# A change to a kernel

A Trainium2 kernel in Tile for eight cores. Each change is traced through the code before it is run; then its result is given, and at the end why.

## The inputs

From the reference program:

~~~python
kernel_name = 'mk_macaron_d1_jaxref_r8_a52be8'
_drawn_inputs = setup_float32
def setup_float32(seed: int=0):
    np.random.seed(seed)
    _w = jnp.asarray
    def _L0_attn_setup():
        import jax, jax.numpy as jnp
        import numpy as np
        E = 256
        H = 3
        key = jax.random.key(0)
        ks = jax.random.split(key, 6)
        B, N = (4, 256)
        x = jax.random.normal(ks[0], (B, N, E), dtype=jnp.float32)
        Wq = jax.random.normal(ks[1], (H, E, E), dtype=jnp.float32) * 0.02
        Wk = jax.random.normal(ks[2], (H, E, E), dtype=jnp.float32) * 0.02
        Wv = jax.random.normal(ks[3], (H, E, E), dtype=jnp.float32) * 0.02
        fc_w = jax.random.normal(ks[4], (E, E), dtype=jnp.float32) * 0.02
        fc_b = jax.random.normal(ks[5], (E,), dtype=jnp.float32) * 0.02
        return {'x': x, 'Wq': Wq, 'Wk': Wk, 'Wv': Wv, 'fc_w': fc_w, 'fc_b': fc_b}
    _L0_attn_in = _L0_attn_setup()
    def _L0_ffn_setup():
        import jax, jax.numpy as jnp
        import numpy as np
        B, S, H = (1, 128, 256)
        F = 128
        E = 16
        K = 2
        NS = 1
        ROUTE_SCALE = 1.0
        key = jax.random.key(0)
        ks = jax.random.split(key, 8)
        def w(k, shape, fan_in):
            return jax.random.normal(k, shape, jnp.float32) * fan_in ** (-0.5)
        return {'hidden_states': jax.random.normal(ks[0], (B, S, H), jnp.float32), 'gate_w': w(ks[1], (H, E), H), 'expert_bias': jnp.zeros((E,), jnp.float32), 'shared_gate_w': w(ks[2], (H, F * NS), H), 'shared_up_w': w(ks[3], (H, F * NS), H), 'shared_down_w': w(ks[4], (F * NS, H), F * NS), 'experts_gate_up': w(ks[5], (E, H, 2 * F), H), 'experts_down': w(ks[6], (E, F, H), F)}
    _L0_ffn_in = _L0_ffn_setup()
    _d = {'L0_attn_x': _L0_attn_in['x'], 'L0_attn_Wq': _L0_attn_in['Wq'], 'L0_attn_Wk': _L0_attn_in['Wk'], 'L0_attn_Wv': _L0_attn_in['Wv'], 'L0_attn_fc_w': _L0_attn_in['fc_w'], 'L0_attn_fc_b': _L0_attn_in['fc_b'], 'L0_ffn_gate_w': _L0_ffn_in['gate_w'], 'L0_ffn_expert_bias': _L0_ffn_in['expert_bias'], 'L0_ffn_shared_gate_w': _L0_ffn_in['shared_gate_w'], 'L0_ffn_shared_up_w': _L0_ffn_in['shared_up_w'], 'L0_ffn_shared_down_w': _L0_ffn_in['shared_down_w'], 'L0_ffn_experts_gate_up': _L0_ffn_in['experts_gate_up'], 'L0_ffn_experts_down': _L0_ffn_in['experts_down']}
    _x0 = _d['L0_attn_x']
    _d['L0_attn_x'] = jax.random.normal(jax.random.fold_in(jax.random.key(0), 1), (4, 512, 256), dtype=_x0.dtype)
    del _x0
    return _d
def setup_float32(seed=0):
    import zlib
    import numpy as np
    out = dict(_drawn_inputs(seed))
    spreads = {'L0_ffn_expert_bias': (0.0, 0.1)}
    factors = {'L0_attn_Wq': 8.0,
     'L0_attn_Wk': 8.0,
     'L0_attn_Wv': 6.719,
     'L0_attn_fc_w': 7.094,
     'L0_attn_fc_b': 4.942}
    for name, (base, spread) in spreads.items():
        noise = np.random.default_rng([zlib.crc32(name.encode()), seed]).standard_normal(out[name].shape)
        drawn = base * np.exp(spread * noise) if base else spread * noise
        out[name] = jnp.asarray(drawn.astype(out[name].dtype))
    for name, factor in factors.items():
        out[name] = (out[name] * factor).astype(out[name].dtype)
    return out
def setup_inputs():
    return {k: jnp.asarray(v).astype(jnp.bfloat16) for k, v in setup_float32(0).items()}
~~~

## The kernel

This version passes the check below.

~~~python
import concourse.bass as bass
import concourse.tile as tile
from concourse import mybir
from concourse.masks import make_identity
from concourse.libnrt import PhysicalAddress, logical_to_physical_core_id, get_dma_mask_from_physical
BF = mybir.dt.bfloat16
F32 = mybir.dt.float32
I32 = mybir.dt.int32
AF = mybir.ActivationFunctionType
ALU = mybir.AluOpType
AX = mybir.AxisListType
POOL = mybir.EngineType.Pool
SP = mybir.EngineType.SP
NE = 16
NH = 3
LN_SET = "natural_log_exp_and_others"
SILU_SET = "silu_and_others"
EXP_SET = "exp_and_others"
PR = {
    "cb1": [31.65, 63.48], "B": [-63.93], "u1": [9.75, 57.25], "wg": [-1.9], "dn": [-3.01], "ln2": [12.15, 55.87], "M": [83.68, -151.56],
    "Z": [85.94, 82.37], "Ze": [-164.71, -55.52], "S": [76.16, -3.24], "mx": [81.55, 36.13], "ex": [-64.43, 783.13], "rc": [87.56, 3.33],
    "V": [17.77, 1171.76], "vv": [97.18, 783.63], "AV": [3.16, -73.85], "ev": [-73.88, -59.58], "AVo": [1195.58, 136.22], "x2": [129.21, 101.67],
    "ln3": [21.65, 59.71], "rt2": [22.15, 20.88], "n1": [0, 0], "n2": [0, 0], "xt": [1157.03, 1196.08], "hw": [0.36], "he": [0.37], "hn": [0.07],
    "cb2": [-20.06, -8.79], "u2": [1197.97, 21.38],
    "ops": [], "fs": [150.0, 150.0], "dr": [0, 0],
}
LANES = (0x001F, 0x03E0, 0xFC00)
def input_shard_spec():
    return {
        "L0_attn_x": ("core_a", ("core_b", "hbm"), None),
        "L0_attn_Wk": (None, None, "core_b"),
        "L0_attn_Wq": (None, None, "hbm"),
        "L0_attn_Wv": (None, None, "core_b"),
        "L0_attn_fc_w": ("hbm", None),
    }
class Ps:
    def __init__(self, n=1):
        self.n, self.users, self.banks = n, [], None
        self.left, self.last = 0, 0.0
class Op:
    pass
class Scheduler:
    LAT = {"pe": 0.2, "act": 0.16, "dve": 0.14, "pool": 0.1}
    def __init__(self, nbanks):
        self.ops, self.nbanks = [], nbanks
    def op(self, eng, fn, deps=(), prio=0, alloc=(), ps=(), at=0.0):
        o = Op()
        o.alts, o.fn, o.prio, o.at = eng, fn, prio, at
        o.deps = [d if isinstance(d, tuple) else (d, 0.0) for d in deps if d is not None]
        o.alloc = list(alloc)
        o.start = None
        o.idx = len(self.ops)
        o.need = sum(p.n for p in o.alloc)
        o.psums = list(alloc) + list(ps)
        for p in o.psums:
            p.users.append(o)
            p.left += 1
        self.ops.append(o)
        return o
    def after(self, o, dep):
        o.deps.append((dep, 0.0))
    def solve(self):
        for o, d in zip(self.ops, PR["ops"]):
            o.prio += d
        for o in self.ops:
            o.wait = len(o.deps)
            o.outs = []
            o.at_eng = {}
        for o in self.ops:
            for d, x in o.deps:
                d.outs.append((o, x))
        live = [o for o in self.ops if o.wait == 0]
        free = {}
        bank = [(0.0, None)] * self.nbanks
        done = 0
        while done < len(self.ops):
            ts = []
            for t, p in bank:
                if p is None:
                    ts.append(t)
                elif p.left == 0:
                    ts.append(p.last + 0.2)
            ts.sort()
            cand, blocked = [], []
            for o in live:
                need = o.need
                best = None
                for eng, cost, *skew in o.alts:
                    s = max(o.at_eng.get(eng, o.at), free.get(eng, 0.0))
                    if need:
                        if len(ts) < need:
                            blocked.append((o.prio, s))
                            continue
                        if ts[need - 1] > s:
                            blocked.append((o.prio, s))
                            s = ts[need - 1]
                    if best is None or s + cost + sum(skew) < best[3] - 1e-9:
                        best = (s, eng, cost, s + cost + sum(skew))
                if best:
                    cand.append((best[0], o.prio, o.idx, o, best[1], best[2]))
            ok = [c for c in cand if not c[3].need or not any(p < c[1] and r <= c[0] for p, r in blocked)] or cand
            assert ok, "no instruction can be placed"
            t0 = min(c[0] for c in ok)
            first = min((c for c in ok if c[0] <= t0 + 1e-9), key=lambda c: (c[1], c[2]))
            s, _, _, o, eng, cost = min((c for c in ok if c[4] == first[4] and c[0] <= t0 + (0.2 if c[1] < 10 else 0.05)), key=lambda c: (c[1], c[2]))
            if eng == "pe" and s < 5.0:
                cost *= 1.6
            o.start, o.end, o.eng = s, s + cost, eng
            free[eng] = s + cost
            for p in o.alloc:
                p.banks = []
                for i in sorted(range(self.nbanks), key=lambda i: bank[i][0] if bank[i][1] is None else (bank[i][1].last + 0.2 if bank[i][1].left == 0 else 1e9)):
                    if len(p.banks) < p.n:
                        p.banks.append(i)
                        bank[i] = (s, p)
            for p in o.psums:
                p.left -= 1
                p.last = max(p.last, o.end)
            live.remove(o)
            done += 1
            for u, x in o.outs:
                u.wait -= 1
                for e, *_ in u.alts:
                    u.at_eng[e] = max(u.at_eng.get(e, u.at), o.end + x + (0.0 if eng == e == "pe" else self.LAT[eng]))
                if u.wait == 0:
                    live.append(u)
        self.ops.sort(key=lambda o: (o.start, o.idx))
        return self.ops
    def fill(self, eng, cost, fn, margin):
        held = [[] for _ in range(self.nbanks)]
        for o in self.ops:
            for p in o.alloc:
                for b in p.banks:
                    held[b].append((o.start - 0.3, max(u.end for u in p.users) + 0.3))
        mine = [o for o in self.ops if o.eng == eng]
        for a, b in zip(mine, mine[1:]):
            n = int((b.start - a.end - margin) / cost)
            free = [k for k in range(self.nbanks) if all(e <= a.end or s >= b.start for s, e in held[k])]
            for i in range(n if free else 0):
                o = Op()
                o.alts, o.prio, o.deps, o.alloc, o.idx, o.eng = [], 999, [], [], a.idx, eng
                o.start = a.end + i * cost
                o.end = o.start + cost
                o.fn = lambda g, k=free[-1]: fn(g, k)
                self.ops.append(o)
        self.ops.sort(key=lambda o: (o.start, o.idx))
def kernel(tc, ins, outs):
    nc = tc.nc
    out = outs[0]
    with (
        tc.sbuf_pool(name="sb", bufs=1) as sb,
        tc.psum_pool(name="pp", bufs=1) as pp,
        tc.manual_schedule(),
    ):
        n_tiles = [0]
        def T(shape, dt=BF, name="t"):
            n_tiles[0] += 1
            return sb.tile(shape, dt, name=f"{name}{n_tiles[0]}")
        banks = [pp.tile([128, 512], F32, name=f"b{i}") for i in range(8)]
        S = Scheduler(8)
        EN = {"pe": nc.tensor, "act": nc.scalar, "dve": nc.vector, "pool": nc.gpsimd}
        def view(p, i=0, dt=F32):
            ap = banks[p.banks[i]][:]
            return ap if dt == F32 else ap.bitcast(dt)
        arr = {}
        clock = [0.97, 0.6]
        def load(dst, src, key, kb):
            nc.sync.dma_start(out=dst, in_=src)
            clock[1] += 0.379
            clock[0] = max(clock[0], clock[1]) + kb / 330.0
            arr[key] = clock[0] + 0.95
        xs = T([128, 2, 256])
        gw = T([128, 2, NE])
        wq, wk, wv = (T([128, NH, 2, 128]) for _ in range(3))
        fcw = T([128, 256])
        gu_w = T([128, NE, 2, 256])
        dn_w = T([128, NE, 256])
        sg_w, su_w = T([128, 2, 128]), T([128, 2, 128])
        sd_w = T([128, 256])
        bias_bf = T([128, NE])
        fcb_bf = T([1, 256])
        for t in range(2):
            load(xs[:, t], ins["L0_attn_x"][t], ("x", t), 60)
        nc.scalar.preload_act_table_set(LN_SET)
        def load_gu(e, n):
            load(gu_w[:, e : e + n], ins["L0_ffn_experts_gate_up"][e : e + n].rearrange("e (p k) f -> p e k f", p=128), None, 131 * n)
            for q in range(n):
                arr["gu", e + q] = arr[None]
        def load_dn(e, n):
            load(dn_w[:, e : e + n], ins["L0_ffn_experts_down"][e : e + n].rearrange("e p f -> p e f"), None, 65.5 * n)
            for q in range(n):
                arr["dn", e + q] = arr[None]
        load_gu(0, 2)
        load(sg_w[:], ins["L0_ffn_shared_gate_w"][:, :].rearrange("(p k) f -> p k f", k=2), "sg", 65.5)
        load(gw[:], ins["L0_ffn_gate_w"][:, :].rearrange("(p k) e -> p k e", k=2), "gw", 37)
        load(su_w[:], ins["L0_ffn_shared_up_w"][:, :].rearrange("(p k) f -> p k f", k=2), "su", 65.5)
        load_gu(2, 2)
        load(bias_bf[:], ins["L0_ffn_expert_bias"][:].rearrange("(o e) -> o e", o=1).broadcast_to([128, NE]), "bias", 19)
        load_gu(4, 2)
        load(sd_w[:], ins["L0_ffn_shared_down_w"][:, :], "sd", 65.5)
        load_gu(6, 2)
        load_dn(0, 4)
        load_gu(8, 2)
        load_gu(10, 2)
        load_dn(4, 4)
        load_gu(12, 2)
        load_gu(14, 2)
        load_dn(8, 4)
        load_dn(12, 4)
        for name, w in (("wk", wk), ("wq", wq)):
            load(w[:], ins["L0_attn_W" + name[1]][:, :, :].rearrange("h (p k) e -> p h k e", k=2), name, 196)
        load(fcw[:], ins["L0_attn_fc_w"][:, :], "fcw", 65.5)
        load(wv[:], ins["L0_attn_Wv"][:, :, :].rearrange("h (p k) e -> p h k e", k=2), "wv", 196)
        load(fcb_bf[:], ins["L0_attn_fc_b"][:].rearrange("(o e) -> o e", o=1), "fcb", 8)
        ident = T([128, 128], name="ident")
        eps = T([128, 1], F32)
        ones = T([128, 128])
        warm = T([128, 256])
        nc.vector.memset(warm[:], 0.0)
        make_identity(nc, ident[:])
        nc.gpsimd.memset(eps[:], 1e-5)
        ident2 = T([128, 128], name="ident2")
        twos = T([1, 128])
        nc.gpsimd.memset(twos[:], 2.0)
        nc.gpsimd.tensor_scalar(ident2[:], ident[:], 2.0, None, op0=ALU.mult)
        nc.gpsimd.memset(ones[:], 1.0)
        gwh = T([128, 2, NE])
        c4 = T([128, 2, 2, 4, 32])
        tie = T([128, NE], F32)
        bias2, bias_half = T([128, 2, NE], F32), T([128, NE], F32)
        nc.gpsimd.memset(c4[:], 0.0)
        for e in range(NE):
            nc.gpsimd.memset(tie[:, e : e + 1], -e * 2.0**-22)
        o_gwh = S.op([("pool", 0.25)], lambda g: g.tensor_scalar(gwh[:], gw[:], 0.5, None, op0=ALU.mult), prio=0, at=arr["gw"] + 0.1)
        o_bias = [S.op([("pool", 0.17)], lambda g, t=t: g.tensor_tensor(bias2[:, t], tie[:], bias_bf[:], op=ALU.add), prio=1, at=arr["bias"] + 0.1) for t in range(2)]
        o_bh = S.op([("pool", 0.17)], lambda g: g.tensor_scalar(bias_half[:], bias2[:, 0], 0.5, None, op0=ALU.add), [o_bias[0]], prio=170)
        xg = [T([128, 4, 2, 128], name="xg") for t in range(2)]
        rcv = [T([128, 4, 256], name="rcv") for t in range(2)]
        mT = T([128, 2, 2, NH * 128], name="mT")
        bT = T([128, 2, 2, NH * 128], name="bT")
        gath = [T([128, 8, 256], name="gath") for t in range(2)]
        def dve(cost, fn, deps, prio, ps=(), at=0.0):
            return S.op([("dve", cost)], fn, deps, prio, ps=ps, at=at)
        def pol(fn, deps, prio, cost=0.12):
            return S.op([("pool", cost)], fn, deps, prio)
        def act(cost, fn, deps, prio, ps=(), at=0.0):
            return S.op([("act", cost)], fn, deps, prio, ps=ps, at=at)
        def pe(cols, fn, deps, prio, alloc=(), ps=(), at=0.0):
            return S.op([("pe", cols / 1950.0)], fn, deps, prio, alloc=alloc, ps=ps, at=at)
        def evac(dst, src, n, deps, prio, p, mul=None, engs="ad", bf=False):
            extra = 0.09 if mul is not None and not isinstance(mul, float) else 0.0
            alts = []
            if "a" in engs:
                alts.append(("act", 0.055 + n * 0.00083 + extra))
            if "d" in engs:
                alts.append(("dve", (0.065 + n * 0.00052) if bf and mul is None else 0.065 + n * 0.00104 + extra * 0.7, PR["he"][0]))
            def fn(g):
                if g is nc.scalar:
                    g.copy(dst, src()) if mul is None else g.mul(dst, src(), mul)
                else:
                    g.tensor_copy(dst, src()) if mul is None else g.tensor_scalar(dst, src(), mul, None, op0=ALU.mult)
            return S.op(alts, fn, deps, prio, ps=[p])
        def tpose(srcs, dst, deps, prio, engs="ad", at=0.0):
            p = Ps()
            n = len(srcs)
            def fn(g):
                for i, s in enumerate(srcs):
                    g.transpose(view(p, 0, BF)[:, 128 * i : 128 * i + 128], s, ident[:])
            o = pe(128 * n, fn, deps, prio, alloc=[p], at=at)
            return evac(dst, lambda: view(p, 0, BF)[:, 0 : 128 * n].rearrange("p (k n) -> p k n", n=128), 128 * n, [o], prio, p, engs=engs, bf=True)
        def halves(ap):
            return [ap[:, 0:128], ap[:, 128:256]]
        def evenodd(ap):
            v = ap.rearrange("p (n k) -> p k n", k=2)
            return [v[:, 0], v[:, 1]]
        def newton(mv, y, deps, prio):
            ve, nv, tt = T([128, 1], F32), T([128, 1], F32), T([128, 1], F32)
            a = S.op([("dve", 0.07), ("pool", 0.18)], lambda g: g.tensor_scalar(ve[:], mv[:, 1:2], 4e-5, None, op0=ALU.add), deps, prio)
            b = S.op([("dve", 0.07), ("pool", 0.15)], lambda g: g.tensor_scalar(y[:].bitcast(I32), ve[:].bitcast(I32), -0.5, 1597463007.0, op0=ALU.mult, op1=ALU.add), [a], prio)
            c = S.op([("dve", 0.07), ("pool", 0.18)], lambda g: g.tensor_scalar(nv[:], ve[:], -0.5, None, op0=ALU.mult), [a], prio)
            def cube(g):
                if g is nc.vector:
                    g.scalar_tensor_tensor(tt[:], y[:], nv[:], y[:], op0=ALU.mult, op1=ALU.mult)
                else:
                    g.tensor_scalar(tt[:], y[:], y[:], nv[:], op0=ALU.mult, op1=ALU.mult)
            def step(g):
                if g is nc.vector:
                    g.scalar_tensor_tensor(y[:], tt[:], 1.5, y[:], op0=ALU.add, op1=ALU.mult)
                else:
                    g.tensor_scalar(y[:], tt[:], 1.5, y[:], op0=ALU.add, op1=ALU.mult)
            for _ in range(2):
                t = S.op([("dve", 0.13, PR["hn"][0]), ("pool", 0.315)], cube, [b, c], prio)
                b = S.op([("dve", 0.07, PR["hn"][0]), ("pool", 0.235)], step, [t], prio)
            return b
        def layernorm(p, dst, deps, prio, split):
            st, mv, y, xn = T([128, 6], F32), T([128, 2], F32), T([128, 1], F32), T([128, 256])
            src = lambda: view(p)[:, 0:256]
            a = dve(0.335, lambda g: g.bn_stats(st[:], src()), deps, prio, ps=[p])
            b = dve(0.075, lambda g: g.bn_aggr(mv[:], st[:]), [a], prio)
            r = newton(mv, y, [b], prio)
            x = dve(0.335, lambda g: g.tensor_scalar(xn[:], src(), mv[:, 0:1], y[:], op0=ALU.subtract, op1=ALU.mult), [r], prio, ps=[p])
            return tpose(split(xn[:]), dst, [x], prio), x
        def select(th, sgn, f, ts, deps, prio):
            sc, sel, w = (T([128, 2, NE], F32) for _ in range(3))
            m8, den, rec = T([128, 2, 8], F32), T([128, 2], F32), T([128, 2], F32)
            sl = slice(ts[0], ts[-1] + 1)
            a = dve(0.08, lambda g: g.tensor_scalar(sc[:, sl], th[:, sl], 0.5 * sgn, 0.5, op0=ALU.mult, op1=ALU.add), deps, prio)
            b = dve(0.1, lambda g: g.tensor_tensor(sel[:, sl], sc[:, sl], bias2[:, sl], op=ALU.add), [a] + o_bias, prio)
            m = [dve(0.085, lambda g, t=t: g.max(m8[:, t], sel[:, t]), [b], prio) for t in ts]
            ws = [
                dve(
                    0.15,
                    lambda g, t=t: g.scalar_tensor_tensor(w[:, t], sel[:, t], m8[:, t, 1:2], sc[:, t], op0=ALU.is_ge, op1=ALU.mult, accum_out=den[:, t : t + 1]),
                    [m[i]],
                    prio,
                )
                for i, t in enumerate(ts)
            ]
            d = dve(0.07, lambda g: g.tensor_scalar(den[:, sl], den[:, sl], 1e-20, None, op0=ALU.add), ws, prio)
            r = dve(0.075, lambda g: g.reciprocal(rec[:, sl], den[:, sl]), [d], prio)
            return [
                dve(
                    0.163,
                    lambda g, t=t: g.tensor_scalar(c4[:, f, t, :, 0:NE], w[:, t].unsqueeze(1).to_broadcast([128, 4, NE]), rec[:, t : t + 1], None, op0=ALU.mult),
                    [r],
                    prio,
                )
                for t in ts
            ]
        def select_raw(th, t, deps, prio):
            sc, sel = T([128, NE], F32), T([128, NE], F32)
            m8, den, rec = T([128, 8], F32), T([128, 1], F32), T([128, 1], F32)
            four = lambda ap: ap.unsqueeze(1).to_broadcast([128, 4, NE])
            a = dve(0.1, lambda g: g.scalar_tensor_tensor(sel[:], th[:], 0.5, bias_half[:], op0=ALU.mult, op1=ALU.add), deps, prio)
            b = dve(0.08, lambda g: g.tensor_scalar(sc[:], th[:], 0.5, 0.5, op0=ALU.mult, op1=ALU.add), deps, prio + 0.01)
            m = dve(0.085, lambda g: g.max(m8[:], sel[:]), [a], prio)
            c = dve(
                0.21,
                lambda g: g.scalar_tensor_tensor(c4[:, 1, t, :, 0:NE], four(sel[:]), m8[:, 1:2], four(sc[:]), op0=ALU.is_ge, op1=ALU.mult, accum_out=den[:]),
                [m, b],
                prio,
            )
            d = dve(0.07, lambda g: g.tensor_scalar(den[:], den[:], 0.5, 2e-20, op0=ALU.mult, op1=ALU.add), [c], 170)
            return c, rec, dve(0.075, lambda g: g.reciprocal(rec[:], den[:]), [d], 170)
        def broadcast_comb(f, t, cB, deps, prio, direct=0, width=4):
            cT = T([128, 1, 128])
            o = tpose([c4[:, f, t].rearrange("p a b -> p (a b)")], cT[:], deps, prio)
            res = []
            for half in range(4 // width):
                p = Ps(width)
                def fn(g, p=p, half=half):
                    for r in range(4):
                        for q in range(width):
                            i = width * half + q
                            g.matmul(
                                view(p, q)[:, 128 * r : 128 * r + 128],
                                ident[32 * i : 32 * i + 16, 36 * i + r : 36 * i + r + 1].to_broadcast([16, 128]),
                                cT[32 * i : 32 * i + 16, 0],
                                start=True,
                                stop=True,
                            )
                m = pe(730, fn, [o], prio + 0.01 * half, alloc=[p])
                for q in range(width):
                    i = width * half + q
                    if width * half + q < direct:
                        res.append((m, p, q))
                    else:
                        res.append(evac(cB[:, 4 * i : 4 * i + 4, t], lambda q=q, p=p: view(p, q).rearrange("p (r n) -> p r n", r=4), 512, [m], prio + 0.002 * i, p))
            return res
        class Unit:
            pass
        def gate_up(kind, e, t, xT_, deps, prio, table, by_tanh):
            u = Unit()
            u.kind, u.e, u.t = kind, e, t
            p = Ps()
            n = u.n = 128 if kind == "s" else 256
            def fn(g):
                ps = view(p).rearrange("p (a n) -> p a n", a=2)
                for half in range(2):
                    if kind == "p":
                        for q in range(2):
                            for k in range(2):
                                g.matmul(ps[:, half, 128 * q : 128 * q + 128], gu_w[:, e + q, k, 128 * half : 128 * half + 128], xT_[:, k], start=k == 0, stop=k == 1)
                    else:
                        for k in range(2):
                            lhs = (su_w if half else sg_w)[:, k] if e < 0 else gu_w[:, e, k, 128 * half : 128 * half + 128]
                            g.matmul(ps[:, half, 0:n], lhs, xT_[:, k], start=k == 0, stop=k == 1)
            at = arr["su"] if e < 0 else arr["gu", e + 1 if kind == "p" else e]
            o = pe(4 * n, fn, deps, prio, alloc=[p], at=at)
            s, u.g = None if by_tanh else T([128, n]), T([128, n])
            c = 0.065 + n * 0.00106
            if by_tanh:
                th, s2 = T([128, n], F32), T([128, n], F32)
                o = act(0.055 + n * 0.00083, lambda g: g.activation(th[:], view(p)[:, 0:n], AF.Tanh, scale=0.5), [o, table], prio, ps=[p])
                o = dve(c, lambda g: g.scalar_tensor_tensor(s2[:], th[:], 1.0, view(p)[:, 0:n], op0=ALU.add, op1=ALU.mult), [o], prio, ps=[p])
                u.og = dve(c, lambda g: g.scalar_tensor_tensor(u.g[:], s2[:], 0.5, view(p)[:, 256 : 256 + n], op0=ALU.mult, op1=ALU.mult), [o], prio, ps=[p])
            else:
                o = act(0.055 + n * 0.00083, lambda g: g.activation(s[:], view(p)[:, 0:n], AF.Silu), [o, table], prio, ps=[p])
                u.og = dve(c, lambda g: g.tensor_tensor(u.g[:], s[:], view(p)[:, 256 : 256 + n], op=ALU.mult), [o], prio, ps=[p])
            u.oa = o
            u.by_tanh = by_tanh
            u.h, u.oh, u.prio = u.g, u.og, prio
            return u
        def weigh(u, cB, src):
            u.h = T([128, 256])
            b = src[u.e // 4]
            if isinstance(b, tuple):
                m, p, i = b
                c = 128 * (u.e % 4)
                u.oh = dve(0.336, lambda g: g.tensor_tensor(u.h[:], u.g[:], view(p, i)[:, c : c + 256], op=ALU.mult), [u.og, m], u.prio + PR["wg"][0], ps=[p])
            else:
                u.oh = S.op(
                    [("dve", 0.205, PR["hw"][0]), ("pool", 0.63)],
                    lambda g: g.tensor_tensor(u.h[:].rearrange("p (a b) -> p a b", a=2), u.g[:].rearrange("p (a b) -> p a b", a=2), cB[:, u.e : u.e + 2, u.t], op=ALU.mult),
                    [u.og, b],
                    u.prio + PR["wg"][0],
                )
        def down(u, acc, deps, first, last, alloc=False, base=None):
            def fn(g):
                a = view(acc)[:, 0:256]
                if base is not None:
                    g.matmul(a, ident2[:], base, start=True, stop=False)
                if u.kind == "p":
                    for q in range(2):
                        g.matmul(a, u.h[:, 128 * q : 128 * q + 128], dn_w[:, u.e + q], start=first and base is None and q == 0, stop=last and q == 1)
                else:
                    g.matmul(a, u.h[:], sd_w[:], start=first and base is None, stop=last, skip_group_check=last)
            at = arr["sd"] if u.e < 0 else arr["dn", u.e + 1]
            n = (512 if u.kind == "p" else 256) + (256 if base is not None else 0)
            return pe(n, fn, [u.oh, *deps], u.prio + PR["dn"][0], alloc=[acc] if alloc else [], ps=[] if alloc else [acc], at=at)
        def chain_down(units, acc, base=None):
            prev = None
            for i, u in enumerate(units):
                prev = down(u, acc, [prev], i == 0, i == len(units) - 1, i == 0, base if i == 0 else None)
            return prev
        with tc.collective(
            replica_groups=[list(range(8))],
            shared_outs=[xg[0][:], xg[1][:], rcv[0][:], rcv[1][:], gath[0][:], gath[1][:], mT[:], bT[:]],
            sems=9,
        ) as cc:
            def send_group(dst, srcs, s):
                for arm in tc.SwitchCoreId([POOL], n=256):
                    par = arm.node_id_4 & 1
                    lg = arm.logical % 128
                    ts = []
                    for j in range(1, 4):
                        ph = PhysicalAddress.from_phys(logical_to_physical_core_id(lg ^ j, par, trn_type="TRN2"))
                        ts.append(bass.RemoteDMATransfer(dma_engine_mask=LANES[j - 1], src=srcs[j - 1], dst=bass.Dst(dst[:, j], rid=ph.rid, pnc=ph.pnc, write_sem=cc.sems[s].sem)))
                    cc.remote_dma_fused(ts, local_sem=cc.sems[8])
                cc.wait_inc(cc.sems[s], 16, acquire=[dst[:, 1:4]])
            def send_block(dst, src, s):
                for arm in tc.SwitchCoreId([POOL], n=256):
                    par = arm.node_id_4 & 1
                    lg = arm.logical % 128
                    q = lg % 4
                    to = [PhysicalAddress.from_phys(logical_to_physical_core_id(lg ^ j, par, trn_type="TRN2")) for j in range(4)]
                    d = dst[:, q // 2, q % 2]
                    cc.remote_dma_fused(
                        [bass.RemoteDMATransfer(dma_engine_mask=0xFFFF, src=src, dsts=[bass.Dst(d, rid=ph.rid, pnc=ph.pnc, write_sem=cc.sems[s].sem) for ph in to])],
                        local_sem=cc.sems[8],
                    )
                cc.wait_inc(cc.sems[s], 64, acquire=[dst[:]])
            def send_root(g, src, s, last):
                for arm in tc.SwitchCoreId([POOL], n=256):
                    par = arm.node_id_4 & 1
                    lg = arm.logical % 128
                    r = lg % 8
                    root = PhysicalAddress.from_phys(logical_to_physical_core_id(lg - r, par, trn_type="TRN2"))
                    mask = lambda ph: get_dma_mask_from_physical(ph % 128, root.phys % 128)
                    if r:
                        cc.remote_dma(g[:, r], src, remote_sem=cc.sems[s], pid=root.pnc, routing_id=root.rid, dma_engine_mask=mask(arm.pa.phys), local_sem=cc.sems[8])
                    else:
                        tot = sum(bin(mask(logical_to_physical_core_id(lg + j, par, trn_type="TRN2"))).count("1") for j in range(1, 8))
                        cc.wait_inc(cc.sems[s], tot, acquire=[g[:, 1:8]])
                    if last:
                        own = bin(mask(arm.pa.phys)).count("1") if r else 0
                        cc.wait_inc(cc.sems[8], 6 * 16 + 2 * own, block_collective=True)
            pw = Ps()
            for i in range(8):
                pe(262, lambda g: g.matmul(view(pw)[:, 0:256], warm[:, 0:128], warm[:], start=True, stop=True), [], -10, alloc=[] if i else [pw], ps=[pw] if i else [], at=0.2)
            for i in range(5):
                pe(256, lambda g: g.matmul(view(pw)[:, 0:256], warm[:, 0:128], warm[:], start=True, stop=True), [], 60, ps=[pw], at=2.7)
            xT = T([128, 2, 256])
            o_xT = []
            for t in range(2):
                p = Ps()
                o_xT.append(None)
                def fn(g, t=t, p=p):
                    for k in range(2):
                        g.transpose(view(p, 0, BF)[:, 128 * k : 128 * k + 128], evenodd(xs[:, t])[k], ident[:])
                o = pe(256, fn, [], 0, alloc=[p], at=arr["x", t])
                o_xT[t] = evac(xT[:, :, 128 * t : 128 * t + 128], lambda p=p: view(p, 0, BF)[:, 0:256].rearrange("p (k n) -> p k n", n=128), 256, [o], 0, p, engs="d" if t else "a", bf=True)
            st1, mv1, lv1, rs1 = T([128, 2, 6], F32), T([128, 2, 2], F32), T([128, 2], F32), T([128, 2], F32)
            ag = []
            for t in range(2):
                a = dve(0.335, lambda g, t=t: g.bn_stats(st1[:, t], xs[:, t]), [], -1, at=arr["x", t])
                ag.append(dve(0.075, lambda g, t=t: g.bn_aggr(mv1[:, t], st1[:, t]), [a], -1))
            o_rs = []
            for t in range(2):
                a = act(0.19, lambda g, t=t: g.activation(lv1[:, t : t + 1], mv1[:, t, 1:2], AF.Ln, bias=eps[:]), [ag[t]], -1)
                o_rs.append(act(0.1, lambda g, t=t: g.activation(rs1[:, t : t + 1], lv1[:, t : t + 1], AF.Exp, scale=-0.5), [a], -1))
            o_silu1 = act(1.283, lambda g: g.preload_act_table_set(SILU_SET), o_rs, -1)
            xnT1 = T([128, 2, 256])
            o_xn = []
            for t in range(2):
                xn = T([128, 256])
                a = dve(0.256, lambda g, t=t, xn=xn: g.tensor_scalar(xn[:], xs[:, t], mv1[:, t, 0:1], rs1[:, t : t + 1], op0=ALU.subtract, op1=ALU.mult), [o_rs[t]], -1)
                o_xn.append(tpose(evenodd(xn[:]), xnT1[:, :, 128 * t : 128 * t + 128], [a], -1, engs="d"))
            pl = Ps()
            def fn(g):
                lg = view(pl)[:, 0:48].rearrange("p (a e) -> p a e", a=3)
                for k in range(2):
                    g.matmul(lg[:, 2], ones[:], gwh[:, k], start=k == 0, stop=k == 1)
                for t in range(2):
                    for k in range(2):
                        g.matmul(lg[:, t], xT[:, k, 128 * t : 128 * t + 128], gwh[:, k], start=k == 0, stop=k == 1)
            o = pe(150, fn, o_xT + [o_gwh], 0, alloc=[pl])
            cs, nl, th1 = T([128, NE], F32), T([128, 2, NE], F32), T([128, 2, NE], F32)
            a = dve(0.08, lambda g: g.tensor_copy(cs[:], view(pl)[:, 32:48]), [o], 0, ps=[pl])
            o_th = []
            for t in range(2):
                b = dve(0.146, lambda g, t=t: g.scalar_tensor_tensor(nl[:, t], cs[:], mv1[:, t, 0:1], view(pl)[:, 16 * t : 16 * t + 16], op0=ALU.mult, op1=ALU.subtract), [a, ag[t]], 0, ps=[pl])
                o_th.append(act(0.2, lambda g, t=t: g.activation(th1[:, t], nl[:, t], AF.Tanh, scale=rs1[:, t : t + 1]), [b, o_silu1], 0))
            cB1 = T([128, NE, 2, 128], name="cB")
            o_c4 = select(th1, -1.0, 0, [0, 1], o_th, 0)
            o_cB1 = [broadcast_comb(0, t, cB1, [o_c4[t]], PR["cb1"][t], width=2 if t else 4) for t in range(2)]
            def weight_product(dst, wa, rhs, scale, deps, prio, at, sem):
                part = T([128, NH * 128])
                p = Ps()
                def fn(g):
                    for h in range(NH):
                        for k in range(2):
                            g.matmul(view(p)[:, 128 * h : 128 * h + 128], wa[:, h, k], rhs(k, h), start=k == 0, stop=k == 1)
                o = pe(768, fn, deps, prio, alloc=[p], at=at)
                o = evac(part[:], lambda: view(p)[:, 0:384], 384, [o], prio, p, mul=scale)
                return (S.op([("pool", 0.5)], lambda g: send_block(dst, part[:], sem), [o], prio), 2.3)
            o_bT = weight_product(bT, wk, lambda k, h: wq[:, h, k], 1.0 / 16, [], PR["B"][0], arr["wq"], 7)
            us = [[], []]
            KINDS = [("s", -1)] + [("p", e) for e in range(0, NE, 2)]
            o_exp = act(1.283, lambda g: g.preload_act_table_set(EXP_SET), [], PR["xt"][0])
            for t in range(2):
                for i, (kind, e) in enumerate(KINDS):
                    late = i >= len(KINDS) - PR["n1"][t]
                    u = gate_up(kind, e, t, xnT1[:, :, 128 * t : 128 * t + 128], [o_xn[t]], PR["u1"][t] + 2 * i, o_exp if late else o_silu1, late)
                    if e >= 0:
                        weigh(u, cB1, o_cB1[t])
                    if not late:
                        S.after(o_exp, u.oa)
                    us[t].append(u)
            for o in o_th:
                S.after(o_exp, o)
            res = [Ps(), Ps()]
            o_own, o_xg, o_ln2 = [], [], []
            for t in range(2):
                o = chain_down(us[t][1:3] + us[t][:1] + us[t][3:], res[t], xs[:, t])
                o, x = layernorm(res[t], xg[t][:, 0], [o], PR["ln2"][t], halves)
                o_ln2.append(x)
                o_own.append(o)
                s = S.op([("pool", 0.5)], lambda g, t=t: send_group(xg[t], [xg[t][:, 0]] * 3, t), [o], 5 + t)
                o_xg.append((s, 2.1))
            fcT = T([128, 2, 128])
            o = tpose(evenodd(fcw[:]), fcT[:], [], PR["M"][0], at=arr["fcw"])
            o_mT = weight_product(mT, wv, lambda k, h: fcT[:, k], 2.0 / 3, [o], PR["M"][1], arr["wv"], 6)
            zT = T([128, 2, NH, 2, 128], name="zT")
            eT = T([128, 2, NH, 4, 128], name="eT")
            vv = T([128, 2, NH, 256], name="vv")
            pe_sb = T([128, 2, 3, 256], name="pe")
            o_e = []
            o_rcv = []
            O = []
            o_x2 = []
            for t in range(2):
                o_z = []
                for h in range(NH):
                    p = Ps()
                    def fn(g, h=h, t=t, p=p):
                        for et in range(2):
                            for k in range(2):
                                g.matmul(view(p)[:, 128 * et : 128 * et + 128], bT[:, k, et, 128 * h : 128 * h + 128], xg[t][:, 0, k], start=k == 0, stop=k == 1)
                    o = pe(512, fn, [o_own[t], o_bT], PR["Z"][t], alloc=[p])
                    o_z.append(evac(zT[:, t, h].rearrange("p a b -> p (a b)"), lambda p=p: view(p)[:, 0:256], 256, [o], PR["Ze"][t], p))
                o_rc = []
                o_et = []
                for h in range(NH):
                    p = Ps()
                    nm, sm, rc = T([128, 1], F32), T([128, 1], F32), T([128, 1], F32)
                    def fn(g, h=h, t=t, p=p):
                        for k in range(2):
                            g.matmul(view(p).rearrange("p (a b) -> p a b", a=4), zT[:, t, h, k], xg[t][:, :, k, :], start=k == 0, stop=k == 1)
                    o = pe(1024, fn, [o_z[h], o_xg[t]], PR["S"][t], alloc=[p])
                    o = dve(0.6, lambda g, p=p, nm=nm: g.tensor_reduce(nm[:], view(p), axis=AX.X, op=ALU.max, negate=True), [o], PR["mx"][t], ps=[p])
                    o = act(0.67, lambda g, p=p, nm=nm, sm=sm, h=h, t=t: g.activation(eT[:, t, h].rearrange("p a b -> p (a b)"), view(p), AF.Exp, bias=nm[:], accum_out=sm[:]), [o, o_exp], PR["ex"][t], ps=[p])
                    o_et.append(o)
                    o_e.append(o)
                    rcp = dve(0.075, lambda g, rc=rc, sm=sm: g.reciprocal(rc[:], sm[:]), [o], PR["rc"][t])
                    o_rc.append((rcp, rc))
                o_v = []
                pv = [Ps(), Ps()]
                for h in range(NH):
                    p, c = (pv[0], 256 * h) if h < 2 else (pv[1], 0)
                    def fn(g, h=h, t=t, p=p, c=c):
                        for k in range(2):
                            g.matmul(view(p)[:, c : c + 256].rearrange("p (a b) -> p a b", a=2), xg[t][:, 0, k], mT[:, k, :, 128 * h : 128 * h + 128], start=k == 0, stop=k == 1)
                    o = pe(512, fn, [o_own[t], o_mT, o if h == 1 else None], PR["V"][t], alloc=[] if h == 1 else [p], ps=[p] if h == 1 else [])
                    o_v.append(evac(vv[:, t, h], lambda p=p, c=c: view(p)[:, c : c + 256], 256, [o, o_rc[h][0]], PR["vv"][t], p, mul=o_rc[h][1][:]))
                pP = [Ps(), Ps(), Ps()]
                for h in range(NH):
                    def fn(g, h=h, t=t, pP=pP):
                        for j in range(1, 4):
                            g.matmul(view(pP[j - 1])[:, 0:256], eT[:, t, h, j], vv[:, t, h], start=h == 0, stop=h == NH - 1)
                    o = pe(768, fn, [o_v[h], o_et[h], o if h else None], PR["AV"][t], alloc=[] if h else pP, ps=pP if h else [])
                    def fn(g, h=h, t=t):
                        if h == 0:
                            g.matmul(view(res[t])[:, 0:256], twos[:], fcb_bf[:], start=False, stop=True, skip_group_check=True)
                        g.matmul(view(res[t])[:, 0:256], eT[:, t, h, 0], vv[:, t, h], start=False, stop=True, skip_group_check=True)
                    o_own_av = pe(256 if h else 512, fn, [o_v[h], o_et[h], o_own_av if h else o_ln2[t]], PR["AVo"][t], ps=[res[t]], at=arr["fcb"])
                ev = [evac(pe_sb[:, t, j], lambda p=pP[j]: view(p)[:, 0:256], 256, [o], PR["ev"][t], pP[j]) for j in range(3)]
                s = S.op([("pool", 0.5)], lambda g, t=t: send_group(rcv[t], [pe_sb[:, t, j] for j in range(3)], 2 + t), ev, 5 + t)
                def fn(g, t=t):
                    for j in range(1, 4):
                        g.matmul(view(res[t])[:, 0:256], ident[:], rcv[t][:, j], start=False, stop=True, skip_group_check=True)
                o_x2.append(pe(768, fn, [o_own_av, (s, 2.1)], PR["x2"][t], ps=[res[t]]))
            cB2 = T([128, NE, 2, 128], name="cB")
            fin, fin_s = T([128, 2, 256]), T([128, 2, 256], F32)
            ov = out[:, :, :].rearrange("(a t) (q p) d -> p a q t d", p=128, t=2)
            def store(t):
                g = gath[t][:].rearrange("p (a q) d -> p a q d", a=2)
                for arm in tc.SwitchCoreId([SP], n=256):
                    if arm.logical % 8 == 0:
                        nc.sync.dma_start(out=ov[:, 0, 0, t], in_=fin[:, t])
                        nc.sync.dma_start(out=ov[:, 0, 1:4, t], in_=g[:, 0, 1:4])
                        nc.sync.dma_start(out=ov[:, 1, :, t], in_=g[:, 1])
            o_silu2 = act(1.283, lambda g: g.preload_act_table_set(SILU_SET), o_e, PR["xt"][1])
            for t in range(2):
                xnT3 = T([128, 2, 128])
                o_xn3, o_ln3 = layernorm(res[t], xnT3[:], [o_x2[t]], PR["ln3"][t], evenodd)
                p = Ps()
                def fn(g, xnT3=xnT3, p=p):
                    for k in range(2):
                        g.matmul(view(p)[:, 0:16], xnT3[:, k], gw[:, k], start=k == 0, stop=k == 1)
                o = pe(60, fn, [o_xn3], PR["rt2"][t], alloc=[p])
                th = T([128, NE], F32)
                o = act(0.08, lambda g, th=th, p=p: g.activation(th[:], view(p)[:, 0:16], AF.Tanh, scale=0.5), [o, o_exp], PR["rt2"][t], ps=[p])
                o_c, rec, o_rec = select_raw(th, t, [o, o_bh], PR["rt2"][t])
                o_cB = broadcast_comb(1, t, cB2, [o_c], PR["cb2"][t], direct=PR["dr"][t])
                us = []
                for i, (kind, e) in enumerate(KINDS):
                    early = i < PR["n2"][t]
                    u = gate_up(kind, e, t, xnT3, [o_xn3], PR["u2"][t] + 2 * i, o_exp if early else o_silu2, early)
                    if e >= 0:
                        weigh(u, cB2, o_cB)
                    us.append(u)
                acc = Ps()
                o = down(us[0], res[t], [o_ln3], False, True)
                o_s = evac(fin_s[:, t], lambda t=t: view(res[t])[:, 0:256], 256, [o], PR["fs"][t], res[t], mul=0.5)
                o = chain_down(us[1:], acc)
                o = dve(0.335, lambda g, t=t, acc=acc, rec=rec: g.scalar_tensor_tensor(fin[:, t], view(acc)[:, 0:256], rec[:], fin_s[:, t], op0=ALU.mult, op1=ALU.add), [o, o_s, o_rec], 9, ps=[acc])
                def fn(g, t=t):
                    send_root(gath[t], fin[:, t], 4 + t, t == 1)
                    store(t)
                S.op([("pool", 0.5)], fn, [o], 9)
            S.solve()
            S.fill("pe", 0.135, lambda g, k: g.matmul(banks[k][:, 0:256], warm[:, 0:128], warm[:], start=True, stop=True), 0.2)
            for o in S.ops:
                o.fn(EN[o.eng])
~~~

## The check

Each version is built for the chip and then run in the instruction-level simulator with its race detector on. The run must end, and the outputs must be finite and agree with the reference within bounds. A version can fail by a data race, a semaphore race, a deadlock, NaN or inf, wrong values, a read of memory that it has not written, or a refusal by the build. The simulator fills memory that was never written with NaN and refuses most reads of bytes that still belong to an earlier tile. Tile gives a tile its slot at its first write; tiles of one tag take their slots in the order in which the code first writes them, while other ready work may be reordered; a deadlock over slots is found when the kernel is built. The race detector takes semaphore waits and drains, with what follows from them, as order. Queue order serves between TensorE's matmuls and transposes, except in the row-tile case below; on another engine it does not order a compute instruction's write after an earlier compute instruction's read, whatever the distance. It also counts as data races, when nothing orders them, two engines on one PSUM bank and 32-partition quadrant, reads included; two matmuls from different row tiles of one tiling mode into one bank and quadrant; and two Pool instructions in which different Q7 cores both read or both write the same 16 partitions, the cores being counted from each operand's start partition. A wait on an engine's compute instruction covers its earlier compute instructions. Most reads of SBUF or PSUM bytes last written under another tensor's name are refused, padding included.

## Change 1, to the kernel above

~~~diff
--- before.py
+++ after.py
@@ -15,12 +15,11 @@
 NH = 3
 LN_SET = "natural_log_exp_and_others"
 SILU_SET = "silu_and_others"
-EXP_SET = "exp_and_others"
 PR = {
     "cb1": [31.65, 63.48], "B": [-63.93], "u1": [9.75, 57.25], "wg": [-1.9], "dn": [-3.01], "ln2": [12.15, 55.87], "M": [83.68, -151.56],
     "Z": [85.94, 82.37], "Ze": [-164.71, -55.52], "S": [76.16, -3.24], "mx": [81.55, 36.13], "ex": [-64.43, 783.13], "rc": [87.56, 3.33],
     "V": [17.77, 1171.76], "vv": [97.18, 783.63], "AV": [3.16, -73.85], "ev": [-73.88, -59.58], "AVo": [1195.58, 136.22], "x2": [129.21, 101.67],
-    "ln3": [21.65, 59.71], "rt2": [22.15, 20.88], "n1": [0, 0], "n2": [0, 0], "xt": [1157.03, 1196.08], "hw": [0.36], "he": [0.37], "hn": [0.07],
+    "ln3": [21.65, 59.71], "rt2": [22.15, 20.88], "xt": [1157.03, 1196.08], "hw": [0.36], "he": [0.37], "hn": [0.07],
     "cb2": [-20.06, -8.79], "u2": [1197.97, 21.38],
     "ops": [], "fs": [150.0, 150.0], "dr": [0, 0],
 }
@@ -102,7 +101,7 @@
             assert ok, "no instruction can be placed"
             t0 = min(c[0] for c in ok)
             first = min((c for c in ok if c[0] <= t0 + 1e-9), key=lambda c: (c[1], c[2]))
-            s, _, _, o, eng, cost = min((c for c in ok if c[4] == first[4] and c[0] <= t0 + (0.2 if c[1] < 10 else 0.05)), key=lambda c: (c[1], c[2]))
+            s, _, _, o, eng, cost = min((c for c in ok if c[4] == first[4] and c[0] <= t0 + (0.05 if c[1] >= 10 else 0.2 if c[1] >= 0 else 0.5)), key=lambda c: (c[1], c[2]))
             if eng == "pe" and s < 5.0:
                 cost *= 1.6
             o.start, o.end, o.eng = s, s + cost, eng
@@ -219,6 +218,8 @@
         nc.vector.memset(warm[:], 0.0)
         make_identity(nc, ident[:])
         nc.gpsimd.memset(eps[:], 1e-5)
+        eps4 = T([128, 1], F32)
+        nc.gpsimd.memset(eps4[:], 4e-5)
         ident2 = T([128, 128], name="ident2")
         twos = T([1, 128])
         nc.gpsimd.memset(twos[:], 2.0)
@@ -292,14 +293,19 @@
                 t = S.op([("dve", 0.13, PR["hn"][0]), ("pool", 0.315)], cube, [b, c], prio)
                 b = S.op([("dve", 0.07, PR["hn"][0]), ("pool", 0.235)], step, [t], prio)
             return b
-        def layernorm(p, dst, deps, prio, split):
+        def layernorm(p, dst, deps, prio, split, table=None):
             st, mv, y, xn = T([128, 6], F32), T([128, 2], F32), T([128, 1], F32), T([128, 256])
             src = lambda: view(p)[:, 0:256]
             a = dve(0.335, lambda g: g.bn_stats(st[:], src()), deps, prio, ps=[p])
             b = dve(0.075, lambda g: g.bn_aggr(mv[:], st[:]), [a], prio)
-            r = newton(mv, y, [b], prio)
+            if table:
+                lv = T([128, 1], F32)
+                r = act(0.19, lambda g: g.activation(lv[:], mv[:, 1:2], AF.Ln, bias=eps4[:]), [b, table], prio)
+                r = act(0.1, lambda g: g.activation(y[:], lv[:], AF.Exp, scale=-0.5), [r], prio)
+            else:
+                r = newton(mv, y, [b], prio)
             x = dve(0.335, lambda g: g.tensor_scalar(xn[:], src(), mv[:, 0:1], y[:], op0=ALU.subtract, op1=ALU.mult), [r], prio, ps=[p])
-            return tpose(split(xn[:]), dst, [x], prio), x
+            return tpose(split(xn[:]), dst, [x], prio), x, r
         def select(th, sgn, f, ts, deps, prio):
             sc, sel, w = (T([128, 2, NE], F32) for _ in range(3))
             m8, den, rec = T([128, 2, 8], F32), T([128, 2], F32), T([128, 2], F32)
@@ -369,7 +375,7 @@
             return res
         class Unit:
             pass
-        def gate_up(kind, e, t, xT_, deps, prio, table, by_tanh):
+        def gate_up(kind, e, t, xT_, deps, prio, table):
             u = Unit()
             u.kind, u.e, u.t = kind, e, t
             p = Ps()
@@ -387,18 +393,11 @@
                             g.matmul(ps[:, half, 0:n], lhs, xT_[:, k], start=k == 0, stop=k == 1)
             at = arr["su"] if e < 0 else arr["gu", e + 1 if kind == "p" else e]
             o = pe(4 * n, fn, deps, prio, alloc=[p], at=at)
-            s, u.g = None if by_tanh else T([128, n]), T([128, n])
+            s, u.g = T([128, n]), T([128, n])
             c = 0.065 + n * 0.00106
-            if by_tanh:
-                th, s2 = T([128, n], F32), T([128, n], F32)
-                o = act(0.055 + n * 0.00083, lambda g: g.activation(th[:], view(p)[:, 0:n], AF.Tanh, scale=0.5), [o, table], prio, ps=[p])
-                o = dve(c, lambda g: g.scalar_tensor_tensor(s2[:], th[:], 1.0, view(p)[:, 0:n], op0=ALU.add, op1=ALU.mult), [o], prio, ps=[p])
-                u.og = dve(c, lambda g: g.scalar_tensor_tensor(u.g[:], s2[:], 0.5, view(p)[:, 256 : 256 + n], op0=ALU.mult, op1=ALU.mult), [o], prio, ps=[p])
-            else:
-                o = act(0.055 + n * 0.00083, lambda g: g.activation(s[:], view(p)[:, 0:n], AF.Silu), [o, table], prio, ps=[p])
-                u.og = dve(c, lambda g: g.tensor_tensor(u.g[:], s[:], view(p)[:, 256 : 256 + n], op=ALU.mult), [o], prio, ps=[p])
+            o = act(0.055 + n * 0.00083, lambda g: g.activation(s[:], view(p)[:, 0:n], AF.Silu), [o, table], prio, ps=[p])
+            u.og = dve(c, lambda g: g.tensor_tensor(u.g[:], s[:], view(p)[:, 256 : 256 + n], op=ALU.mult), [o], prio, ps=[p])
             u.oa = o
-            u.by_tanh = by_tanh
             u.h, u.oh, u.prio = u.g, u.og, prio
             return u
         def weigh(u, cB, src):
@@ -460,6 +459,7 @@
                         local_sem=cc.sems[8],
                     )
                 cc.wait_inc(cc.sems[s], 64, acquire=[dst[:]])
+            sent = []
             def send_root(g, src, s, last):
                 for arm in tc.SwitchCoreId([POOL], n=256):
                     par = arm.node_id_4 & 1
@@ -537,15 +537,13 @@
             o_bT = weight_product(bT, wk, lambda k, h: wq[:, h, k], 1.0 / 16, [], PR["B"][0], arr["wq"], 7)
             us = [[], []]
             KINDS = [("s", -1)] + [("p", e) for e in range(0, NE, 2)]
-            o_exp = act(1.283, lambda g: g.preload_act_table_set(EXP_SET), [], PR["xt"][0])
+            o_exp = act(1.283, lambda g: g.preload_act_table_set(LN_SET), [], PR["xt"][0])
             for t in range(2):
                 for i, (kind, e) in enumerate(KINDS):
-                    late = i >= len(KINDS) - PR["n1"][t]
-                    u = gate_up(kind, e, t, xnT1[:, :, 128 * t : 128 * t + 128], [o_xn[t]], PR["u1"][t] + 2 * i, o_exp if late else o_silu1, late)
+                    u = gate_up(kind, e, t, xnT1[:, :, 128 * t : 128 * t + 128], [o_xn[t]], PR["u1"][t] + 2 * i, o_silu1)
                     if e >= 0:
                         weigh(u, cB1, o_cB1[t])
-                    if not late:
-                        S.after(o_exp, u.oa)
+                    S.after(o_exp, u.oa)
                     us[t].append(u)
             for o in o_th:
                 S.after(o_exp, o)
@@ -553,7 +551,7 @@
             o_own, o_xg, o_ln2 = [], [], []
             for t in range(2):
                 o = chain_down(us[t][1:3] + us[t][:1] + us[t][3:], res[t], xs[:, t])
-                o, x = layernorm(res[t], xg[t][:, 0], [o], PR["ln2"][t], halves)
+                o, x, _ = layernorm(res[t], xg[t][:, 0], [o], PR["ln2"][t], halves, o_exp if t else None)
                 o_ln2.append(x)
                 o_own.append(o)
                 s = S.op([("pool", 0.5)], lambda g, t=t: send_group(xg[t], [xg[t][:, 0]] * 3, t), [o], 5 + t)
@@ -630,23 +628,23 @@
                         nc.sync.dma_start(out=ov[:, 0, 0, t], in_=fin[:, t])
                         nc.sync.dma_start(out=ov[:, 0, 1:4, t], in_=g[:, 0, 1:4])
                         nc.sync.dma_start(out=ov[:, 1, :, t], in_=g[:, 1])
-            o_silu2 = act(1.283, lambda g: g.preload_act_table_set(SILU_SET), o_e, PR["xt"][1])
             for t in range(2):
                 xnT3 = T([128, 2, 128])
-                o_xn3, o_ln3 = layernorm(res[t], xnT3[:], [o_x2[t]], PR["ln3"][t], evenodd)
+                o_xn3, o_ln3, o_r = layernorm(res[t], xnT3[:], [o_x2[t]], PR["ln3"][t], evenodd, None if t else o_exp)
+                if t == 0:
+                    o_silu2 = act(1.283, lambda g: g.preload_act_table_set(SILU_SET), o_e + [o_r], PR["xt"][1])
                 p = Ps()
                 def fn(g, xnT3=xnT3, p=p):
                     for k in range(2):
                         g.matmul(view(p)[:, 0:16], xnT3[:, k], gw[:, k], start=k == 0, stop=k == 1)
                 o = pe(60, fn, [o_xn3], PR["rt2"][t], alloc=[p])
                 th = T([128, NE], F32)
-                o = act(0.08, lambda g, th=th, p=p: g.activation(th[:], view(p)[:, 0:16], AF.Tanh, scale=0.5), [o, o_exp], PR["rt2"][t], ps=[p])
+                o = act(0.08, lambda g, th=th, p=p: g.activation(th[:], view(p)[:, 0:16], AF.Tanh, scale=0.5), [o, o_silu2], PR["rt2"][t], ps=[p])
                 o_c, rec, o_rec = select_raw(th, t, [o, o_bh], PR["rt2"][t])
                 o_cB = broadcast_comb(1, t, cB2, [o_c], PR["cb2"][t], direct=PR["dr"][t])
                 us = []
                 for i, (kind, e) in enumerate(KINDS):
-                    early = i < PR["n2"][t]
-                    u = gate_up(kind, e, t, xnT3, [o_xn3], PR["u2"][t] + 2 * i, o_exp if early else o_silu2, early)
+                    u = gate_up(kind, e, t, xnT3, [o_xn3], PR["u2"][t] + 2 * i, o_silu2)
                     if e >= 0:
                         weigh(u, cB2, o_cB)
                     us.append(u)
@@ -656,7 +654,8 @@
                 o = chain_down(us[1:], acc)
                 o = dve(0.335, lambda g, t=t, acc=acc, rec=rec: g.scalar_tensor_tensor(fin[:, t], view(acc)[:, 0:256], rec[:], fin_s[:, t], op0=ALU.mult, op1=ALU.add), [o, o_s, o_rec], 9, ps=[acc])
                 def fn(g, t=t):
-                    send_root(gath[t], fin[:, t], 4 + t, t == 1)
+                    sent.append(t)
+                    send_root(gath[t], fin[:, t], 4 + t, len(sent) == 2)
                     store(t)
                 S.op([("pool", 0.5)], fn, [o], 9)
             S.solve()
~~~

### Trace

**Step 1. Hunks in order.**
- Constants: `EXP_SET` goes; `n1`, `n2` leave `PR`. No memory.
- `solve`: the look-ahead window becomes 0.05, 0.2, or 0.5 for a negative priority. It alters emission order and bank choice.
- `eps4`: a new [128,1] F32 tile, set by a Pool memset to 4e-5.
- `layernorm`: an optional `table`, a new tile `lv`, ACT Ln and Exp writing `y`, and a third return value `r`.
- `gate_up`: loses `by_tanh` and the tiles `th`, `s2`.
- `sent = []`, used by the final sends; touches the wait on `cc.sems[8]`.
- `o_exp` now loads `LN_SET`; the first-layer loop always uses `o_silu1`.
- Layer norm before attention: table for t=1 only.
- Layer norm after attention: table for t=0 only; `o_silu2` is created inside the loop with dependency `o_r`.
- Router Tanh now depends on `o_silu2`.
- Final send: `last` becomes `len(sent) == 2`.

**Step 2. Names and arity.** `n1` and `n2` were used by `late`, `early`; both lines are gone. `gate_up` takes seven parameters and both calls give seven. `layernorm` returns three values, and both calls unpack three (`o, x, _` and `o_xn3, o_ln3, o_r`). `if table:` tests an `Op`, which defines neither a length nor a truth method, so it is true. `o_silu2` is bound at t=0 before the first Tanh and unit use it. No name is left unbound.

**Step 3. Are `eps4`, `lv`, `y` written before they are read?** `nc.gpsimd.memset(eps4[:], 4e-5)` is emitted at once, ahead of every scheduled op. Ln writes `lv` with dependencies `[b, table]`, where `b` is the `bn_aggr` that writes `mv`. Exp depends on Ln and writes `y`; `x` depends on `[r]`. Each call makes its own tiles, and the lambdas capture that call's locals. The rebinding of `r` does not matter because no lambda reads it. Bias is a per-partition F32 pointer in SBUF, which ACTIVATE accepts.

**Step 4. Same number as Newton?** Newton computes 1/sqrt(var + 4e-5) from `ve = mv[:,1:2] + 4e-5`. The new path computes exp(-0.5·ln(var + 4e-5)). The residual is doubled by `ident2`, so variance is four times larger and 4e-5 is four times 1e-5. Both layer norms read that doubled residual, the second including `twos`. Values agree to far below bf16 rounding.

**Step 5. Which table is active at each function?** Order on ACT is by dependency:
- First Ln/Exp use `LN_SET`, then `o_silu1` depends on `o_rs`.
- Tanh `o_th` and all 18 Silu ops depend on `o_silu1`; `o_exp` depends on every `u.oa` and every `o_th`. No Silu can follow `o_exp` before the second load.
- After `o_exp`, the softmax Exp depends on `o_exp`, as does Ln for t=1. The Trainium skill's page "ScalarE: Activation LUTs" says the natural-log set holds both exp and ln.
- `o_silu2` depends on `o_e + [o_r]`, with six softmax ops and the t=0 Exp of the second norm.

Could the t=1 Ln of the first norm fall after `o_silu2`? The t=1 softmax ops need `o_xg[1]`, whose send needs `o_own[1]`, the norm's output; so that Ln comes first. The t=1 second norm may come after `o_silu2`, and it uses Newton, with no table. The router Tanh now runs under the Silu set, as first-layer `o_th` does with `o_silu1`. Copies and multiplies on ACT are fillers in every set. Every function meets its own set.

**Step 6. A dependency cycle?** `o_silu2` needs `o_r`, which needs `o_x2[0]`, which needs `o_own_av` and the send `2 + 0`; these need `o_et`, `o_v` and `o_exp`. None of them needs `o_silu2`. Acyclic.

**Step 7. Can the scheduler run out of banks?** `res[0]` and `res[1]` hold two of eight. Second-layer `gate_up` for t=0 takes one bank per unit and keeps it until Silu, hence until `o_silu2`, hence until the t=1 softmax. If those units took the remaining banks before the t=1 scores, `assert ok` would fire.

Taking the end of the t=0 softmax as zero:
- t=0 needs value evacuation and AV (about 1.5), evacuation (0.5), send (2.6), `x2` (0.4), norm and transpose (about 1.5), so units are ready near 6.5.
- t=1, in the worst order, does Ln/Exp right after (0.3), normalise and transpose (about 1), send (2.6), then three scores (1.5), ending near 5.5.

The scores carry priority -3.24 against 1197.97 for the units, and the `blocked` rule refuses a lower-priority allocation once a score is ready. So the scores get their banks first. The margin is about 1, by estimate only; the exact schedule cannot be formed by hand.

For t=1 units, `o_x2[0]` and the norm allocate no bank, so they cannot be shut out by them. `broadcast_comb` needs four banks, and gate units free theirs after `u.og`, which does not wait on weights.

**Step 8. Lifetimes in `res`.** The new ACT ops read only `mv`, `lv`. `bn_stats` and the normalising op keep `ps=[p]`, and the first `AVo` still waits on `o_ln2[t]`, which follows `bn_stats` through `r`. No write overtakes a reader.

**Step 9. Does the wider window break an order?** It chooses only among `live` ops, whose dependencies are placed. `at_eng` bounds starts, and the list is sorted by start. Only order among independent ops changes.

**Step 10. The final wait.** `sent.append(t)` runs at emission; the second call sees length 2 whichever t it is. Before it, six fused sends and two root sends have been emitted: 6·16 + 2·own, where own is zero on the root. The old form would have waited too early had t=1 been emitted first; the new one cannot. `sems[4 + t]` waits are unchanged, one per t.

**Step 11. Space.** Added: `eps4` and a few `lv`; the removed Tanh tiles were never created with `n1 = n2 = 0`. Growth is tiny.

**Step 12. Weighing.** No race, unwritten read or wrong table was found. The riskiest new access is Ln reading under the table loaded by `o_exp`, closed by `[b, table]` on one side and `o_e + [o_r]` on the other. The remaining doubt is the greedy bank allocation of step 7, which would stop the build. The forecast is a pass.

Verdict before the run: it passes the check (chance of passing: 88 in 100).

### Result

The version passed the check.

## Why change 1 passed

A near version deadlocked:

~~~text
concourse.bass_interp.DeadlockException: Deadlock detected!
 Core 2 deadlocked waiting for Sem105 (collective_4_88), sem=0 is_ge 80 in instruction I-12074
 Core 2 deadlocked waiting for Sem109 (collective_8_88), sem=112 is_ge 128 in instruction I-4558
~~~

From that version to this one (the hunks that bear on the fault; 9 others are left out):

~~~diff
--- before.py
+++ after.py
@@ -461,4 +460,5 @@
                     )
                 cc.wait_inc(cc.sems[s], 64, acquire=[dst[:]])
+            sent = []
             def send_root(g, src, s, last):
                 for arm in tc.SwitchCoreId([POOL], n=256):
@@ -657,5 +655,6 @@
                 o = dve(0.335, lambda g, t=t, acc=acc, rec=rec: g.scalar_tensor_tensor(fin[:, t], view(acc)[:, 0:256], rec[:], fin_s[:, t], op0=ALU.mult, op1=ALU.add), [o, o_s, o_rec], 9, ps=[acc])
                 def fn(g, t=t):
-                    send_root(gath[t], fin[:, t], 4 + t, t == 1)
+                    sent.append(t)
+                    send_root(gath[t], fin[:, t], 4 + t, len(sent) == 2)
                     store(t)
                 S.op([("pool", 0.5)], fn, [o], 9)
~~~

The easiest place to break is the last Pool send. The two `send_root` ops do not depend on each other, so `solve` may place them in either order. They carry priority 9, and the 0.5 window is only for negative priorities, so the wider window can move them only by shifting other ops. The near version still passes `t == 1` as `last`; its line for the window is not printed.

The message shows `collective_8` at 112, needing 128, and `collective_4` at 0. The target is `6 * 16 + 2 * own`; 128 gives own = 16, and 112 = 96 + 16, so six fused sends and one root send had counted. With own = 16, core 2 is not the root and receives no rows on slot 4; there only the join after its t=0 send raises the slot, padding it up to the root's total, the 80 of the message. At 0, core 2 had not passed its t=0 root send. So t=1 was emitted first, and its `block_collective=True` wait demanded both root sends. By the tool rule such a wait runs on Pool and holds this collective's later sends, and the t=0 send was one of them.

Here `sent.append(t)` and `len(sent) == 2` put that wait on the second emitted send, whichever t it is. The original `t == 1` passed, so its schedule must have placed t=0 first. Which order this version emits is not printed. The table moves also hold: Ln follows `[b, table]`, and the Silu reload waits on `o_e + [o_r]`.

On a chip. No chip run of this version is shown, and a pass in the simulator leaves that open.

The trace in hindsight. The forecast was right, and step 10 decided it: the recount of 6·16 + 2·own holds, and its remark on the old form matches the near run, though it says waits "too early" without reaching the hang.

Step 7, "`o_x2[0]` and the norm allocate no bank": the norm's `tpose` has `alloc=[p]`, one bank; the path to its Exp takes none.

Step 8, "read only `mv`, `lv`": Ln also reads `eps4`.

Step 9, "Only order among independent ops changes": bank choice changes too, as step 1 says.

Step 11, "Growth is tiny": the two norms that take the table no longer create Newton's `ve`, `nv` and `tt`, six tiles in all, against one `eps4` and two `lv` added, so the space used shrinks.

Step 7's timing margin was a guess; the pass settles that banks sufficed for this schedule. Step 5's Tanh in the Silu set rests on existing use, and step 12 names the table, not the send order, as riskiest.

To carry over. When a change lets a scheduler reorder independent sends, check that a blocking final wait is tied to the last send emitted, not to a fixed loop index.
